# A change to a kernel

A Trainium2 kernel in Tile for eight cores. Each change is traced through the code before it is run; then its result is given, and at the end why.

## The inputs

From the reference program:

~~~python
kernel_name = 'mk_macaron_d1_jaxref_r8_aba1bb'
~~~

The reference program's inputs, by name, type and shape, before any split over the cores:

~~~text
L0_attn_x: bfloat16 [16, 256, 128]
L0_attn_w_q: bfloat16 [16, 128, 64]
L0_attn_w_k: bfloat16 [16, 128, 64]
L0_attn_w_v: bfloat16 [16, 128, 64]
L0_attn_w_o: bfloat16 [1024, 128]
L0_ffn_gate_weight: bfloat16 [8, 128]
L0_ffn_ln_gamma: bfloat16 [128]
L0_ffn_ln_beta: bfloat16 [128]
L0_ffn_wi: bfloat16 [8, 128, 512]
L0_ffn_wo: bfloat16 [8, 512, 128]
L0_ffn_conf_w1: bfloat16 [64, 128]
L0_ffn_conf_b1: bfloat16 [64]
L0_ffn_conf_w2: bfloat16 [1, 64]
L0_ffn_conf_b2: bfloat16 [1]
L0_ffn_comp_w: bfloat16 [1, 128]
L0_ffn_comp_b: bfloat16 [1]
~~~

## The kernel

This version passes the check below.

~~~python
import concourse.bass as bass
import concourse.tile as tile
from concourse import mybir
from concourse.libnrt import get_dma_mask_from_physical, logical_to_physical_core_id
from concourse.masks import make_identity
F32 = mybir.dt.float32
BF = mybir.dt.bfloat16
F16 = mybir.dt.float16
ALU = mybir.AluOpType
ACTF = mybir.ActivationFunctionType
AX = mybir.AxisListType
EPS = 1e-5
NE = 8
CAP = 256
NSLOT = 1024
LIM = 128
BIG = 16384.0
RLO, RHI = 1e-30, 1e30
I32 = mybir.dt.int32
ALL = [list(range(8))]
def input_shard_spec():
    return {"L0_attn_x": (("core_a", "core_b", "hbm"), None, None)}
def kernel(tc, ins, outs):
    nc = tc.nc
    ins = {k: v[tuple(slice(None) for _ in v.shape)] for k, v in ins.items()}
    outs = [o[tuple(slice(None) for _ in o.shape)] for o in outs]
    V, S, T, G = nc.vector, nc.scalar, nc.tensor, nc.gpsimd
    with (
        tc.sbuf_pool(name="cst", bufs=1) as cst,
        tc.sbuf_pool(name="wk", bufs=1) as wk,
        tc.sbuf_pool(name="rot", bufs=2) as rot,
        tc.psum_pool(name="pa", bufs=1) as pa,
        tc.psum_pool(name="pb", bufs=1) as pb,
        tc.manual_schedule(engines={mybir.EngineType.PE, mybir.EngineType.Activation, mybir.EngineType.DVE}),
    ):
        def psA(k, dtype=F32, w=1024):
            return pa.tile([128, w], dtype, name=f"psA{k}", tag=f"psA{k}", offset=4096 * k)
        def psE(k):
            return pa.tile([128, 512], F32, name=f"psE{k}", tag=f"psE{k}", offset=2048 * k)
        def psB(k, dtype=F32, w=512):
            return pb.tile([128, w], dtype, name=f"psB{k}", tag=f"psB{k}")
        X = wk.tile([128, 4, 128], BF, name="X")
        gw = cst.tile([10, 128], BF, name="gw")
        nc.sync.dma_start(out=X[:].rearrange("p (b r) h -> p b r h", b=2),
                          in_=ins["L0_attn_x"].rearrange("b (p r) h -> p b r h", r=2))
        nc.scalar.dma_start(out=gw[0:8, :], in_=ins["L0_ffn_gate_weight"])
        nc.scalar.dma_start(out=gw[8:9, :], in_=ins["L0_ffn_ln_gamma"].rearrange("(o h) -> o h", o=1))
        nc.sync.dma_start(out=gw[9:10, :], in_=ins["L0_ffn_ln_beta"].rearrange("(o h) -> o h", o=1))
        WI = cst.tile([128, NE, 512], BF, name="WI")
        WO = cst.tile([128, NE, 4, 128], BF, name="WO")
        nc.sync.dma_start(out=WI[:], in_=ins["L0_ffn_wi"].rearrange("e h i -> h e i"))
        nc.sync.dma_start(out=WO[:], in_=ins["L0_ffn_wo"].rearrange("e (p c) h -> p e c h", c=4))
        WQ = cst.tile([128, 16, 64], BF, name="WQ")
        WK = cst.tile([128, 16, 64], BF, name="WK")
        WV = cst.tile([128, 16, 64], BF, name="WV")
        WP = cst.tile([128, 8, 128], BF, name="WP")
        WIv = WI[:].rearrange("h e (i c) -> h e i c", c=4)
        S.preload_act_table_set("natural_log_exp_and_others")
        ones = cst.tile([128, 512], BF, name="ones")
        V.memset(ones[:], 1.0)
        eps1 = cst.tile([128, 1], F32, name="eps1")
        V.memset(eps1[:], EPS)
        eps2 = cst.tile([128, 1], F32, name="eps2")
        V.memset(eps2[:], EPS * EPS)
        pid = V.partition_id()
        idb = cst.tile([128, 128], BF, name="idb")
        make_identity(nc, idb[:])
        tie = cst.tile([128, NE], F32, name="tie")
        G.iota(tie[:], pattern=[[1, NE]], base=0, channel_multiplier=0, allow_small_or_imprecise_dtypes=True)
        us = cst.tile([128, 128], BF, name="us")
        G.affine_select(out=us[:], in_=ones[:, 0:128], pattern=[[1, 128]], compare_op=ALU.is_gt, fill=0.0,
                        base=0, channel_multiplier=-1)
        ui = cst.tile([128, 128], BF, name="ui")
        G.affine_select(out=ui[:], in_=ones[:, 0:128], pattern=[[1, 128]], compare_op=ALU.is_ge, fill=0.0,
                        base=0, channel_multiplier=-1)
        usb = cst.tile([128, 128], BF, name="usb")
        G.affine_select(out=usb[:], in_=us[:], pattern=[[1, 128]], compare_op=ALU.not_equal, fill=-BIG,
                        base=0, channel_multiplier=-1)
        c1 = cst.tile([128, 16], BF, name="c1")
        G.memset(c1[:], 1.0 / 128)
        bigc = cst.tile([128, 32], BF, name="bigc")
        G.memset(bigc[:], BIG / 128)
        ec = cst.tile([128, 2, 8], BF, name="ec")
        G.iota(ec[:], pattern=[[0, 2], [1, 8]], base=0, channel_multiplier=0, allow_small_or_imprecise_dtypes=True)
        class Moe:
            pass
        def warm(n, k, w=512):
            p = psB(k)
            for _ in range(n):
                T.matmul(p[:, 0:w], ones[:, 0:128], ones[:, 0:w], start=True, stop=True)
        def m_new(x, nm, banks=None):
            M = Moe()
            M.x, M.nm, M.bk = x, nm, banks
            for f in ("st", "mv", "r", "nb", "xn", "xnT", "mx", "oh", "base", "pl", "pr", "cnt", "rx", "pd"):
                setattr(M, f, {})
            M.rkd = []
            M.rkt = wk.tile([128, 4, 8], F32, name=nm + "rkt")
            M.gkt = wk.tile([128, 4], F32, name=nm + "gkt")
            M.slot = wk.tile([128, 4], F32, name=nm + "slot")
            M.dt = wk.tile([128, 4, 8], F32, name=nm + "dt")
            return M
        def tl(M, f, b, shape, dt=F32):
            if b in getattr(M, f):
                return getattr(M, f)[b]
            t = wk.tile(shape, dt, name=f"{M.nm}{f}{b}")
            getattr(M, f)[b] = t
            return t
        def m_stat(M, b, i):
            if i == 0:
                tl(M, "st", b, [128, 2, 6])
                tl(M, "mv", b, [128, 2, 2])
            V.bn_stats(out=M.st[b][:, i, :], in_=M.x[b][:, i, :])
            if i == 1:
                for k in range(2):
                    V.bn_aggr(out=M.mv[b][:, k, :], in_=M.st[b][:, k, :])
        def m_rs(M, b, two=True):
            a = wk.tile([128, 2], F32, name=f"{M.nm}a{b}")
            if two:
                S.activation(a[:], M.mv[b][:, :, 1], ACTF.Ln, scale=1.0 + EPS, bias=eps2[:])
            else:
                S.activation(a[:], M.mv[b][:, :, 1], ACTF.Ln, bias=eps1[:])
            S.activation(tl(M, "rx", b, [128, 2])[:], a[:], ACTF.Exp, scale=-0.5)
            if not two:
                M.r[b] = M.rx[b]
        def m_r1(M, b):
            a = wk.tile([128, 2], F32, name=f"{M.nm}a1{b}")
            S.activation(a[:], M.mv[b][:, :, 1], ACTF.Ln, bias=eps1[:])
            S.activation(tl(M, "r", b, [128, 2])[:], a[:], ACTF.Exp, scale=-0.5)
        def m_xn(M, b, engines):
            r, mv = M.rx[b], M.mv[b]
            xn = tl(M, "xn", b, [128, 2, 128], BF)
            if "S" in engines:
                nb = tl(M, "nb", b, [128, 2])
                V.scalar_tensor_tensor(out=nb[:], in0=mv[:, :, 0], scalar=-1.0, in1=r[:], op0=ALU.mult,
                                       op1=ALU.mult)
            for i in range(2):
                if engines[i] == "S":
                    S.activation(xn[:, i, :], M.x[b][:, i, :], ACTF.Identity, scale=r[:, i:i + 1],
                                 bias=nb[:, i:i + 1])
                else:
                    (V if engines[i] == "V" else G).tensor_scalar(
                        out=xn[:, i, :], in0=M.x[b][:, i, :], scalar1=mv[:, i, 0:1], scalar2=r[:, i:i + 1],
                        op0=ALU.subtract, op1=ALU.mult)
        def m_tr(M, b, k, on_act=False):
            pt = psB(k, BF, 1024)
            for i in range(2):
                T.transpose(pt[:, i * 128:(i + 1) * 128], M.xn[b][:, i, :], idb[:])
            xnT = tl(M, "xnT", b, [128, 256], BF)
            (S.copy if on_act else V.tensor_copy)(xnT[:], pt[:, 0:256])
        def mm(o, l, rr, st=False, last=False):
            T.matmul(o, l, rr, start=st, stop=last, skip_group_check=True)
        def m_logit(M, b, k):
            pl = M.pl[b] = psB(k)
            for i, g in enumerate((bh, bl)):
                mm(pl[:, 0:16], ones[:, 0:128], g[:].rearrange("p j e -> p (j e)"), st=i == 0)
            for i in range(2):
                for g in (gh, gl):
                    mm(pl[:, 8 * i:8 * i + 8], M.xnT[b][:, i * 128:(i + 1) * 128], g[:], last=g is gl)
        def b8(t2):
            return t2.unsqueeze(2).to_broadcast([128, 2, 8])
        def be(t8):
            return t8.unsqueeze(1).to_broadcast([128, 2, 8])
        def m_top(M, b):
            L = M.pl[b][:, 0:16].rearrange("p (j e) -> p j e", j=2)
            mx = tl(M, "mx", b, [128, 2])
            V.tensor_reduce(out=mx[:], in_=L, axis=AX.X, op=ALU.max)
            oh = tl(M, "oh", b, [128, 2, 8], BF)
            V.tensor_tensor(out=oh[:], in0=L, in1=b8(mx[:]), op=ALU.is_ge)
            d = M.dt[:, 2 * b:2 * b + 2, :]
            V.tensor_tensor(out=d, in0=L, in1=b8(mx[:]), op=ALU.subtract)
            S.activation(d, d, ACTF.Exp)
        def m_rank0(M, b, k):
            pr = M.pr[b] = psB(k)
            mm(pr[:, 0:32], ones[:, 0:128], bigc[:], st=True)
            mm(pr[:, 16:32].rearrange("p (j e) -> p j e", j=2), ones[:, 0:128], ec[:])
            mm(pr[:, 16:32], ones[:, 0:128], c1[:])
            if b == 1:
                for q in range(2):
                    mm(pr[:, 0:32].rearrange("p (g e) -> p g e", g=4), ones[:, 0:128],
                       M.oh[0][:, q, :].unsqueeze(1).to_broadcast([128, 4, 8]))
        def m_rank(M, b, k=None):
            pr = M.pr[b]
            oh = M.oh[b]
            both = pr[:, 0:32].rearrange("p (r j e) -> p r j e", r=2, j=2)
            mm(pr[:, 0:32].rearrange("p (r f) -> p r f", r=2), usb[:],
               oh[:].rearrange("p j e -> p (j e)").unsqueeze(1).to_broadcast([128, 2, 16]))
            mm(both[:, :, 0, :], us[:], be(oh[:, 1, :]))
            mm(both[:, :, 1, :], ui[:], be(oh[:, 0, :]), last=True)
            if b == 1:
                pc = psB(k)
                for q in range(4):
                    mm(pc[:, 0:8], ones[:, 0:128], M.oh[q // 2][:, q % 2, :], st=q == 0, last=q == 3)
                S.copy(tl(M, "cnt", 0, [128, 8])[:], pc[:, 0:8])
        def m_slot(M, b):
            pr = M.pr[b]
            m4 = wk.tile([128, 4], F32, name=f"{M.nm}sl{b}")
            V.tensor_reduce(out=m4[:], in_=pr[:, 0:32].rearrange("p (g e) -> p g e", g=4), axis=AX.X, op=ALU.min)
            if b == 1:
                M.over = wk.tile([128, 1], F32, name=M.nm + "ov")
                V.tensor_reduce(out=M.over[:], in_=M.cnt[0][:], axis=AX.X, op=ALU.max)
            V.scalar_tensor_tensor(out=M.slot[:, 2 * b:2 * b + 2], in0=m4[:, 0:2], scalar=float(LIM), in1=m4[:, 2:4],
                                   op0=ALU.is_lt, op1=ALU.mult)
            if b == 1:
                M.flag = wk.tile([128, 1], I32, name=M.nm + "flag")
                V.tensor_scalar(out=M.flag[:], in0=M.over[:], scalar1=float(LIM), scalar2=None, op0=ALU.is_gt)
                M.s16 = wk.tile([128, 4], F16, name=M.nm + "s16")
                V.tensor_copy(M.s16[:], M.slot[:])
        def m_rk(M, b):
            V.tensor_copy(M.rkt[:, 2 * b:2 * b + 2, :], M.pr[b][:, 0:16].rearrange("p (j e) -> p j e", j=2))
        def m_base(M, b):
            hr = wk.tile([128, 2, 2], F32, name=f"{M.nm}hr{b}")
            G.tensor_scalar(out=hr[:, 0, :], in0=M.r[b][:, 0:2], scalar1=0.5, scalar2=1.0, op0=ALU.mult, op1=ALU.add)
            G.tensor_tensor(out=hr[:, 1, :], in0=M.mv[b][:, :, 0], in1=M.r[b][:, 0:2], op=ALU.mult)
            G.tensor_scalar(out=hr[:, 1, :], in0=hr[:, 1, :], scalar1=-0.5, scalar2=None, op0=ALU.mult)
            base = tl(M, "base", b, [128, 2, 128])
            for i in range(2):
                G.tensor_scalar(out=base[:, i, :], in0=M.x[b][:, i, :], scalar1=hr[:, 0, i:i + 1],
                                scalar2=hr[:, 1, i:i + 1], op0=ALU.mult, op1=ALU.add)
        def m_dsel(M, hf, j, eng=V):
            eng.tensor_scalar(out=M.D[:, hf, j, :], in0=iota[:, hf * 512:(hf + 1) * 512],
                            scalar1=M.slot[:, j:j + 1], scalar2=None, op0=ALU.is_equal)
        def m_disp(M, hf, j):
            if j == 0:
                M.pd[hf] = psB(M.bk[hf])
            T.matmul(M.pd[hf][:], M.xn[j // 2][:, j % 2, :], M.D[:, hf, j, :], start=j == 0, stop=j == 3)
        def second(M):
            r2 = wk.tile([128, 4, 8], F32, name="o_r2", tag="o_r2")
            for b in range(2):
                rb = r2[:, 2 * b:2 * b + 2, :]
                V.tensor_scalar(out=rb, in0=M.rkt[:, 2 * b:2 * b + 2, :], scalar1=float(LIM - 1), scalar2=0.0, op0=ALU.subtract,
                                op1=ALU.max)
                V.tensor_tensor(out=rb, in0=rb, in1=M.oh[b][:], op=ALU.mult)
            with tc.For_i(0, NE, 1) as e:
                s2 = wk.tile([128, 4], F32, name="o_s2", tag="o_s2")
                V.tensor_copy(s2[:], r2[:, :, bass.ds(e, 1)].rearrange("p j o -> p (j o)"))
                D2 = wk.tile([128, 4, 128], BF, name="o_D2", tag="o_D2")
                p2 = psB(M.bk[2])
                c2 = psA(1, BF, 2048)
                for j in range(4):
                    V.tensor_scalar(out=D2[:, j, :], in0=iota[:, 0:128], scalar1=s2[:, j:j + 1], scalar2=None,
                                    op0=ALU.is_equal)
                    T.matmul(p2[:, 0:128], M.xn[j // 2][:, j % 2, :], D2[:, j, :], start=j == 0, stop=j == 3)
                for j in range(4):
                    T.transpose(c2[:, j * 128:(j + 1) * 128], D2[:, j, :], idb[:])
                C2 = wk.tile([128, 512], BF, name="o_C2", tag="o_C2")
                V.tensor_copy(C2[:], c2[:, 0:512])
                X2 = wk.tile([128, 128], BF, name="o_X2", tag="o_X2")
                V.tensor_scalar(out=X2[:], in0=p2[:, 0:128], scalar1=gam, scalar2=bet, op0=ALU.mult, op1=ALU.add)
                wi2 = wk.tile([128, 512], BF, name="o_wi", tag="o_wi")
                V.tensor_copy(wi2[:], WI[:, bass.ds(e, 1), :].rearrange("h o i -> h (o i)"))
                wo2 = wk.tile([128, 4, 128], BF, name="o_wo", tag="o_wo")
                V.tensor_copy(wo2[:], WO[:, bass.ds(e, 1), :, :].rearrange("p o c h -> p (o c) h"))
                wi2v = wi2[:].rearrange("h (i c) -> h i c", c=4)
                h2 = psA(0)
                for c in range(4):
                    T.matmul(h2[:, c * 128:(c + 1) * 128], wi2v[:, :, c], X2[:], start=True, stop=True)
                H2 = wk.tile([128, 4, 128], BF, name="o_H2", tag="o_H2")
                S.activation(H2[:].rearrange("p c t -> p (c t)"), h2[:, 0:512], ACTF.Gelu)
                o2 = p2[:, 128:256]
                for c in range(4):
                    T.matmul(o2, H2[:, c, :], wo2[:, c, :], start=c == 0, stop=c == 3)
                e2 = wk.tile([128, 128], BF, name="o_e2", tag="o_e2")
                V.tensor_copy(e2[:], o2)
                q2 = h2
                for j in range(4):
                    T.matmul(q2[:, j * 128:(j + 1) * 128], C2[:, j * 128:(j + 1) * 128], e2[:], start=True, stop=True)
                for j in range(4):
                    V.scalar_tensor_tensor(out=M.base[j // 2][:, j % 2, :], in0=q2[:, j * 128:(j + 1) * 128],
                                           scalar=M.gkt[:, j:j + 1], in1=M.base[j // 2][:, j % 2, :], op0=ALU.mult, op1=ALU.add)
        def m_alloc(M):
            M.D = wk.tile([128, 2, 4, 512], BF, name="D", tag="D")
            M.XT = [wk.tile([128, w], BF, name=f"XT{i}", tag=f"XT{i}") for i, w in enumerate((256, 256, 256, 256))]
            M.C = wk.tile([128, NE, 512], BF, name="C", tag="C")
        def m_main(M, emit, done, last=False):
            nm = M.nm
            D, XT, C = M.D, M.XT, M.C
            cnt = M.cnt[0]
            every = wk.tile([128, 8, 8], F32, name=nm + "every")
            with tc.collective(replica_groups=ALL, shared_outs=[every[:]], sems=1) as cc:
                (rs,) = cc.sems
                cc.remote_dma_broadcast_einops(every[:], cnt[:], remote_sem=rs, repeat="R p e -> S p R e")
                cc.wait_inc(rs, 16, acquire=[every[:]])
            S.preload_act_table(ACTF.Gelu)
            phs, eos, pos = {}, {}, {}
            sm = wk.tile([128, 4], F32, name=nm + "sm")
            off = wk.tile([128, 8], F32, name=nm + "off")
            em = wk.tile([128, 8, 8], F32, name=nm + "em")
            wt = wk.tile([128, 4], F32, name=nm + "wt")
            gr = wk.tile([128, 4, 8], F32, name=nm + "gr")
            def onehots(k):
                for e in (2 * k, 2 * k + 1):
                    V.tensor_scalar(out=C[:, e, :], in0=bc[:], scalar1=pidx[:, e:e + 1], scalar2=None, op0=ALU.is_equal)
            def gates(k):
                if k == 0:
                    V.tensor_reduce(out=sm[:], in_=M.dt[:], axis=AX.X, op=ALU.add)
                    V.tensor_tensor(out=em[:], in0=every[:].rearrange("p r e -> p e r"),
                                    in1=mask[:].unsqueeze(1).to_broadcast([128, 8, 8]), op=ALU.mult)
                elif k == 1:
                    V.reciprocal(wt[:], sm[:])
                    V.tensor_reduce(out=off[:], in_=em[:], axis=AX.X, op=ALU.add)
                elif k == 2:
                    V.tensor_tensor(out=gr[:], in0=M.rkt[:], in1=off[:].unsqueeze(1).to_broadcast([128, 4, 8]),
                                    op=ALU.add)
                    V.tensor_scalar(out=gr[:], in0=gr[:], scalar1=float(CAP), scalar2=0.5, op0=ALU.is_lt, op1=ALU.mult)
                else:
                    V.tensor_reduce(out=M.gkt[:], in_=gr[:], axis=AX.X, op=ALU.add)
                    V.tensor_tensor(out=M.gkt[:], in0=M.gkt[:], in1=wt[:], op=ALU.mult)
            def ffn1(e):
                ph = phs[e] = psE(e % 4)
                for c in range(4):
                    T.matmul(ph[:, c * 128:(c + 1) * 128], WIv[:, e, :, c], XT[e // 2][:, (e % 2) * 128:(e % 2 + 1) * 128],
                             start=True, stop=True)
                H = Hs[e] = rot.tile([128, 4, 128], BF, name="H", bufs=6)
                S.activation(H[:].rearrange("p c t -> p (c t)"), ph[:], ACTF.Gelu)
            Hs = {}
            def ffn2(e):
                if e % 2 == 0:
                    pos[e // 2] = psB(M.bk[2 + e // 2 % 2])
                po = pos[e // 2]
                for c in range(4):
                    T.matmul(po[:, (e % 2) * 128:(e % 2 + 1) * 128], Hs[e][:, c, :], WO[:, e, c, :],
                             start=c == 0, stop=c == 3)
            def evac(k):
                eo = eos[k] = rot.tile([128, 256], BF, name="eo", bufs=3)
                V.tensor_copy(eo[:], pos[k][:, 0:256])
            def disp(js, hf):
                js = [j for j in js if (hf, j) not in done]
                for j in js:
                    m_dsel(M, hf, j)
                return js
            for j in disp(range(4), 0):
                m_disp(M, 0, j)
            pbc = psB(M.bk[3], F16, 1024)
            for j in range(4):
                T.transpose(pbc[:, j * 128:(j + 1) * 128], M.s16[:, j:j + 1].to_broadcast([128, 128]), id16[:])
            bc = wk.tile([128, 512], F16, name=nm + "bc")
            for b in range(2):
                if b not in M.rkd:
                    m_rk(M, b)
            more = nc.values_load(M.flag[0:1, 0:1], min_val=0, max_val=1)
            def xt(k):
                S.activation(XT[k][:], M.pd[0][:, k * 256:(k + 1) * 256], ACTF.Identity, scale=gam, bias=bet)
            xt(0)
            for b in range(2):
                if b not in M.base:
                    m_base(M, b)
            with tc.If(more > 0):
                for k in range(4):
                    gates(k)
                second(M)
            js = disp(range(4), 1)
            for j in js[:2]:
                m_disp(M, 1, j)
            xt(1)
            ffn1(0)
            for j in js[2:]:
                m_disp(M, 1, j)
            ffn1(1)
            V.tensor_copy(bc[:], pbc[:, 0:512])
            onehots(0)
            for k in (2, 3):
                V.tensor_scalar(out=XT[k][:], in0=M.pd[1][:, (k - 2) * 256:(k - 1) * 256], scalar1=gam, scalar2=bet,
                                op0=ALU.mult, op1=ALU.add)
            ffn1(2)
            ffn1(3)
            onehots(1)
            ffn2(0)
            ffn1(4)
            ffn2(1)
            ffn1(5)
            evac(0)
            onehots(2)
            ffn2(2)
            ffn1(6)
            ffn2(3)
            ffn1(7)
            gates(0)
            evac(1)
            gates(1)
            onehots(3)
            pcs = [psB(M.bk[0]), psB(M.bk[1])]
            def comb(k, b):
                for i in range(2):
                    for a in range(2):
                        j = 2 * b + i
                        T.matmul(pcs[b][:, i * 128:(i + 1) * 128], C[:, 2 * k + a, j * 128:(j + 1) * 128],
                                 eos[k][:, a * 128:(a + 1) * 128], start=(k == 0 and a == 0 and i == 0),
                                 stop=(k == 3 and a == 1), skip_group_check=True)
            comb(0, 0)
            comb(0, 1)
            ffn2(4)
            ffn2(5)
            evac(2)
            gates(2)
            ffn2(6)
            ffn2(7)
            evac(3)
            gates(3)
            comb(1, 0)
            comb(1, 1)
            comb(2, 0)
            comb(3, 0)
            comb(2, 1)
            comb(3, 1)
            if not last:
                S.preload_act_table_set("natural_log_exp_and_others")
            for b in range(2):
                for i in range(2):
                    emit(2 * b + i, pcs[b][:, i * 128:(i + 1) * 128], M.gkt[:, 2 * b + i:2 * b + i + 1], M.base[b][:, i, :])
        M1 = m_new([X[:, 0:2, :], X[:, 2:4, :]], "m1", (1, 3, 2, 0))
        for j in range(4):
            m_stat(M1, j // 2, j % 2)
        pgw = psB(0, BF, 1024)
        T.transpose(pgw[:, 0:10], gw[:], idb[0:10, 0:10])
        gate10 = cst.tile([128, 10], F32, name="gate10")
        S.copy(gate10[:], pgw[:, 0:10])
        gate, gam, bet = gate10[:, 0:8], gate10[:, 8:9], gate10[:, 9:10]
        gg = cst.tile([128, 8], F32, name="gg")
        G.tensor_scalar(out=gg[:], in0=gate, scalar1=gam, scalar2=None, op0=ALU.mult)
        gh = cst.tile([128, 8], BF, name="gh")
        gl = cst.tile([128, 8], BF, name="gl")
        G.tensor_copy(gh[:], gg[:])
        G.tensor_tensor(out=gl[:], in0=gg[:], in1=gh[:], op=ALU.subtract)
        bg = cst.tile([128, 8], F32, name="bg")
        G.tensor_scalar(out=bg[:], in0=gate, scalar1=bet, scalar2=None, op0=ALU.mult)
        G.tensor_scalar(out=tie[:], in0=tie[:], scalar1=-(2.0 ** -24), scalar2=None, op0=ALU.mult)
        G.tensor_tensor(out=bg[:], in0=bg[:], in1=tie[:], op=ALU.add)
        bh = cst.tile([128, 2, 8], BF, name="bh")
        bl = cst.tile([128, 2, 8], BF, name="bl")
        bgb = bg[:].unsqueeze(1).to_broadcast([128, 2, 8])
        G.tensor_copy(bh[:], bgb)
        G.tensor_tensor(out=bl[:], in0=bgb, in1=bh[:], op=ALU.subtract)
        m_rs(M1, 0)
        m_rs(M1, 1)
        iota = cst.tile([128, NSLOT], F16, name="iota")
        G.iota(iota[:], pattern=[[1, NSLOT]], base=1, channel_multiplier=0, allow_small_or_imprecise_dtypes=True)
        id16 = cst.tile([128, 128], F16, name="id16")
        G.tensor_copy(id16[:], idb[:])
        pidx = cst.tile([128, NE], F32, name="pidx")
        G.iota(pidx[:], pattern=[[128, NE]], base=1, channel_multiplier=1, allow_small_or_imprecise_dtypes=True)
        mtab = cst.tile([128, 8, 8], F32, name="mtab")
        G.memset(mtab[:], 1.0)
        G.affine_select(out=mtab[:], in_=mtab[:], pattern=[[1, 8], [-1, 8]], compare_op=ALU.is_gt, fill=0.0,
                        base=0, channel_multiplier=0)
        vaug = wk.tile([128, 4, 16, 65], BF, name="vaug")
        G.memset(vaug[:, :, :, 64:65], 1.0)
        m_xn(M1, 0, "VS")
        m_xn(M1, 1, "VS")
        m_r1(M1, 0)
        m_r1(M1, 1)
        warm(4, 3)
        m_tr(M1, 0, 1)
        m_tr(M1, 1, 2)
        warm(1, 3)
        m_logit(M1, 0, 0)
        m_logit(M1, 1, 1)
        m_rank0(M1, 0, 3)
        m_top(M1, 0)
        m_top(M1, 1)
        warm(1, 2)
        m_rank(M1, 0)
        m_rank0(M1, 1, 2)
        m_rank(M1, 1, 0)
        warm(3, 1)
        mask = cst.tile([128, 8], F32, name="mask")
        V.tensor_copy(mask[:], mtab[:, bass.ds(pid, 1), :].rearrange("p a r -> p (a r)"))
        m_slot(M1, 0)
        m_rk(M1, 0)
        M1.rkd.append(0)
        m_slot(M1, 1)
        for w, src in ((WQ, ins["L0_attn_w_q"].rearrange("h d k -> d h k")),
                       (WK, ins["L0_attn_w_k"].rearrange("h d k -> d h k")),
                       (WV, ins["L0_attn_w_v"].rearrange("h d k -> d h k")),
                       (WP, ins["L0_attn_w_o"].rearrange("(c p) d -> p c d", p=128))):
            V.memset(w[0:1, 0, 0:1], 0.0)
            nc.sync.dma_start(out=w[:], in_=src)
        m_alloc(M1)
        x1 = [wk.tile([128, 2, 128], F32, name=f"x1{b}") for b in range(2)]
        A = m_new(x1, "at")
        def emit1(j, pcj, wkj, basej):
            b, i = divmod(j, 2)
            V.scalar_tensor_tensor(out=x1[b][:, i, :], in0=pcj, scalar=wkj, in1=basej, op0=ALU.mult, op1=ALU.add)
            if i == 1:
                if b == 1:
                    m_xn(A, 0, "VS")
                m_stat(A, b, 0)
                m_stat(A, b, 1)
                m_rs(A, b, two=False)
        m_main(M1, emit1, ())
        base2 = {}
        x2 = [wk.tile([128, 2, 128], F32, name=f"x2{b}") for b in range(2)]
        QK = wk.tile([128, 16, 512], BF, name="QK")
        wqf = WQ[:].rearrange("d h k -> d (h k)")
        wkf = WK[:].rearrange("d h k -> d (h k)")
        wvf = WV[:].rearrange("d h k -> d (h k)")
        def a_base(b):
            hr = wk.tile([128, 2, 2], F32, name=f"athr{b}")
            G.tensor_scalar(out=hr[:, 0, :], in0=A.r[b][:, 0:2], scalar1=1.0, scalar2=None, op0=ALU.add)
            G.tensor_tensor(out=hr[:, 1, :], in0=A.mv[b][:, :, 0], in1=A.r[b][:, 0:2], op=ALU.mult)
            G.tensor_scalar(out=hr[:, 1, :], in0=hr[:, 1, :], scalar1=-1.0, scalar2=None, op0=ALU.mult)
            bs = base2[b] = wk.tile([128, 2, 128], F32, name=f"base2{b}")
            for i in range(2):
                G.tensor_scalar(out=bs[:, i, :], in0=x1[b][:, i, :], scalar1=hr[:, 0, i:i + 1],
                                scalar2=hr[:, 1, i:i + 1], op0=ALU.mult, op1=ALU.add)
        def vproj(j, hf):
            p = psB(3)
            T.matmul(p[:], A.xnT[j // 2][:, (j % 2) * 128:(j % 2 + 1) * 128], wvf[:, hf * 512:(hf + 1) * 512],
                     start=True, stop=True)
            S.copy(vaug[:, j, hf * 8:(hf + 1) * 8, 0:64], p[:].rearrange("p (h k) -> p h k", h=8))
        def qkproj(u):
            b, hp = divmod(u, 8)
            p = psB(0 if u == 0 else 2)
            ps = (p, psB(1) if u == 0 else p)
            for i, w in enumerate((wqf, wkf)):
                T.matmul(ps[i][:, i * 256:(i + 1) * 256], w[:, hp * 128:(hp + 1) * 128], A.xnT[b][:], start=True,
                         stop=True)
            if u == 0:
                V.tensor_copy(QK[:, u, 0:256], ps[0][:, 0:256])
                S.copy(QK[:, u, 256:512], ps[1][:, 256:512])
            else:
                V.tensor_copy(QK[:, u, :], p[:])
        PTs, zns, zts, paccs = {}, {}, {}, {}
        rcs = wk.tile([128, 16, 4], F32, name="rcs")
        def score(u):
            ps = psA(u % 2)
            for mi in range(2):
                for a in range(2):
                    T.matmul(ps[:, a * 512 + mi * 256:a * 512 + mi * 256 + 256],
                             QK[64 * a:64 * a + 64, u, 256 + mi * 128:256 + mi * 128 + 128],
                             QK[64 * a:64 * a + 64, u, 0:256], start=True, stop=True)
            PT = PTs[u] = rot.tile([128, 2, 2, 256], BF, name="PT", bufs=3)
            S.activation(PT[:].rearrange("p a m q -> p (a m q)"), ps[:], ACTF.Exp, scale=0.125)
        def pv(u, mid=None):
            b, hp = divmod(u, 8)
            PT = PTs[u]
            pz = psB(u % 2)
            for qt in range(2):
                for a in range(2):
                    o = (qt * 2 + a) * 65
                    for mi in range(2):
                        T.matmul(pz[:, o:o + 65], PT[:, a, mi, qt * 128:(qt + 1) * 128],
                                 vaug[:, 2 * b + mi, 2 * hp + a, :], start=mi == 0, stop=mi == 1)
            pzv = pz[:, 0:260].rearrange("p (g k) -> p g k", g=4)
            rc = rcs[:, u, :]
            V.reciprocal(rc, pzv[:, :, 64])
            if mid:
                mid()
            if hp % 2 == 0:
                zns[u // 2] = rot.tile([128, 2, 256], BF, name="zn", bufs=3)
            V.tensor_tensor(out=zns[u // 2][:, :, (hp % 2) * 128:(hp % 2 + 1) * 128].rearrange(
                                "p q (a k) -> p q a k", a=2),
                            in0=pzv[:, :, 0:64].rearrange("p (q a) k -> p q a k", q=2),
                            in1=rc.rearrange("p (q a) -> p q a", q=2).unsqueeze(3).to_broadcast([128, 2, 2, 64]),
                            op=ALU.mult)
        def ztr(g, k, on_act=False):
            pzt = psB(k, BF, 1024)
            for qt in range(2):
                for c in range(2):
                    T.transpose(pzt[:, (qt * 2 + c) * 128:(qt * 2 + c + 1) * 128],
                                zns[g][:, qt, c * 128:(c + 1) * 128], idb[:])
            zT = zts[g] = rot.tile([128, 512], BF, name="zT", bufs=6)
            (S.copy if on_act else V.tensor_copy)(zT[:], pzt[:, 0:512])
        def zproj(g):
            b, k = divmod(g, 4)
            if k == 0:
                paccs[b] = psB(0 if b else 2)
            po = paccs[b]
            for qt in range(2):
                for c in range(2):
                    mm(po[:, qt * 128:(qt + 1) * 128], zts[g][:, (qt * 2 + c) * 128:(qt * 2 + c + 1) * 128],
                       WP[:, 2 * k + c, :], st=k == 0 and c == 0 and qt == 0, last=k == 3 and c == 1)
        M3 = m_new(x2, "m3", (0, 3, 2, 1))
        fin = [wk.tile([128, 7, 256], BF, name=f"fin{b}") for b in range(2)]
        def clear_fin(k):
            for f in fin:
                V.memset(f[0:1, k, 0:1], 0.0)
                G.memset(f[:, k, :], 0.0)
        def zout(b, *its):
            for i in its or range(2):
                V.tensor_tensor(out=x2[b][:, i, :], in0=paccs[b][:, i * 128:(i + 1) * 128], in1=base2[b][:, i, :],
                                op=ALU.add)
        def attn_max():
            QKF = QK[:].rearrange("p u t -> p (u t)")
            VF = vaug[:].rearrange("p j h k -> p j (h k)")
            Z2 = wk.tile([128, 4, 1024], BF, name="g_Z")
            with tc.For_i(0, 8, 1) as hp:
                qk = wk.tile([128, 2, 512], BF, name="g_q", tag="g_q")
                vd = wk.tile([128, 4, 130], BF, name="g_v", tag="g_v")
                for b in range(2):
                    V.tensor_copy(qk[:, b, :], QKF[:, bass.ds(hp * 512 + b * 4096, 512)])
                V.tensor_copy(vd[:], VF[:, :, bass.ds(hp * 130, 130)])
                for b in range(2):
                    for a in range(2):
                        for qt in range(2):
                            p = slice(64 * a, 64 * a + 64)
                            ps = psB(2)
                            T.matmul(ps[:, 0:256], qk[p, b, qt * 128:qt * 128 + 128],
                                     qk[p, b, 256:512], start=True, stop=True)
                            nm = wk.tile([128, 1], F32, name="g_nm", tag="g_nm")
                            V.tensor_reduce(out=nm[:], in_=ps[:, 0:256], axis=AX.X, op=ALU.max)
                            V.tensor_scalar(out=nm[:], in0=nm[:], scalar1=-0.125, scalar2=None, op0=ALU.mult)
                            P = wk.tile([128, 256], BF, name="g_P", tag="g_P")
                            S.activation(P[:], ps[:, 0:256], ACTF.Exp, scale=0.125, bias=nm[:])
                            pt = psB(3, BF, 1024)
                            for mi in range(2):
                                T.transpose(pt[:, mi * 128:(mi + 1) * 128], P[:, mi * 128:(mi + 1) * 128], idb[:])
                            PT = wk.tile([128, 256], BF, name="g_PT", tag="g_PT")
                            V.tensor_copy(PT[:], pt[:, 0:256])
                            pz = psB(0)
                            for mi in range(2):
                                T.matmul(pz[:, 0:65], PT[:, mi * 128:(mi + 1) * 128],
                                         vd[:, 2 * b + mi, a * 65:a * 65 + 65],
                                         start=mi == 0, stop=mi == 1)
                            rc = wk.tile([128, 1], F32, name="g_rc", tag="g_rc")
                            V.reciprocal(rc[:], pz[:, 64:65])
                            V.tensor_scalar(out=Z2[:, 2 * b + qt, bass.ds(hp * 128 + a * 64, 64)],
                                            in0=pz[:, 0:64], scalar1=rc[:], scalar2=None, op0=ALU.mult)
            for j in range(4):
                zt = wk.tile([128, 1024], BF, name="g_zt", tag="g_zt")
                pt = psB(3, BF, 1024)
                for c in range(8):
                    T.transpose(pt[:, c * 128:(c + 1) * 128], Z2[:, j, c * 128:(c + 1) * 128], idb[:])
                V.tensor_copy(zt[:], pt[:])
                po = psB(0)
                for c in range(8):
                    T.matmul(po[:, 0:128], zt[:, c * 128:(c + 1) * 128], WP[:, c, :], start=c == 0, stop=c == 7)
                V.tensor_tensor(out=x2[j // 2][:, j % 2, :], in0=po[:, 0:128], in1=base2[j // 2][:, j % 2, :], op=ALU.add)
        m_xn(A, 1, "GG")
        warm(8, 0)
        m_tr(A, 0, 2)
        warm(1, 3)
        qkproj(0)
        vproj(0, 0)
        qkproj(1)
        score(0)
        vproj(1, 0)
        qkproj(2)
        a_base(0)
        a_base(1)
        mids = {1: (0, 1), 3: (1, 1), 5: (2, 0), 7: (3, 0), 9: (2, 1), 11: (3, 1)}
        todo = {
            2: [lambda: clear_fin(0), lambda: clear_fin(1)],
            4: [lambda: clear_fin(2)],
            5: [lambda: clear_fin(3)],
            6: [lambda: clear_fin(4)],
            7: [lambda: clear_fin(5)],
            8: [lambda: clear_fin(6)],
            13: [lambda: zproj(0), lambda: zproj(1)],
            14: [lambda: zproj(2), lambda: zproj(3)],
            15: [lambda: m_alloc(M3)],
        }
        for u in range(16):
            if u + 1 < 16:
                score(u + 1)
            if u in mids:
                vproj(*mids[u])
            def mid():
                if u >= 4 and u % 2 == 0:
                    ztr((u - 4) // 2, 3)
                if u == 2:
                    m_tr(A, 1, 3)
                if u + 3 < 16:
                    qkproj(u + 3)
                if u == 15:
                    zout(0, 0)
            if u > 0:
                pv(u - 1, mid)
            else:
                mid()
            for f in todo.get(u, ()):
                f()
        inr = wk.tile([128, 64], BF, name="inr")
        aflag = wk.tile([128, 1], I32, name="aflag")
        def in_range(k):
            rcf = rcs[:].rearrange("p u g -> p (u g)")
            if k == 0:
                return V.tensor_scalar(out=inr[:], in0=rcf, scalar1=RLO, scalar2=None, op0=ALU.is_ge)
            V.scalar_tensor_tensor(out=inr[:], in0=rcf, scalar=RHI, in1=inr[:], op0=ALU.is_le, op1=ALU.mult)
        pv(15, lambda: zout(0, 1))
        ztr(6, 3, True)
        in_range(0)
        m_stat(M3, 0, 0)
        in_range(1)
        m_stat(M3, 0, 1)
        m_rs(M3, 0)
        zproj(4)
        ztr(7, 3)
        zproj(5)
        pok = psB(1)
        T.matmul(pok[:, 0:64], ones[:, 0:128], inr[:], start=True, stop=True)
        lowest = wk.tile([128, 1], F32, name="lowest")
        V.tensor_reduce(out=lowest[:], in_=pok[:, 0:64], axis=AX.X, op=ALU.min)
        m_xn(M3, 0, "VG")
        V.tensor_scalar(out=aflag[:], in0=lowest[:], scalar1=127.5, scalar2=None, op0=ALU.is_lt)
        m_r1(M3, 0)
        m_base(M3, 0)
        zproj(6)
        zproj(7)
        zout(1)
        m_tr(M3, 0, 2, True)
        warm(4, 1)
        m_stat(M3, 1, 0)
        m_stat(M3, 1, 1)
        m_rs(M3, 1)
        unsafe = nc.values_load(aflag[0:1, 0:1], min_val=0, max_val=1)
        with tc.If(unsafe > 0):
            attn_max()
            for b in range(2):
                m_stat(M3, b, 0)
                m_stat(M3, b, 1)
                m_rs(M3, b)
            m_xn(M3, 0, "SG")
            m_tr(M3, 0, 2)
            m_r1(M3, 0)
            m_base(M3, 0)
        m_logit(M3, 0, 2)
        m_rank0(M3, 0, 3)
        m_xn(M3, 1, "VS")
        m_top(M3, 0)
        warm(1, 0)
        m_tr(M3, 1, 1)
        m_rank(M3, 0)
        m_r1(M3, 1)
        warm(1, 0)
        m_rank0(M3, 1, 2)
        m_slot(M3, 0)
        m_logit(M3, 1, 1)
        warm(2, 0)
        m_top(M3, 1)
        m_dsel(M3, 0, 0)
        m_rank(M3, 1, 1)
        m_disp(M3, 0, 0)
        warm(2, 1)
        m_slot(M3, 1)
        m_dsel(M3, 0, 1)
        m_disp(M3, 0, 1)
        x3 = [wk.tile([128, 2, 128], BF, name=f"x3{b}") for b in range(2)]
        def emit3(j, pcj, wkj, basej):
            V.scalar_tensor_tensor(out=x3[j // 2][:, j % 2, :], in0=pcj, scalar=wkj, in1=basej, op0=ALU.mult, op1=ALU.add)
        m_main(M3, emit3, ((0, 0), (0, 1)), last=True)
        o = outs[0].rearrange("(r b) (p a) h -> p r b (a h)", b=2, a=2)
        with tc.collective(replica_groups=ALL, shared_outs=[fin[0][:], fin[1][:]], sems=2) as cc:
            for arm in tc.SwitchCoreId([mybir.EngineType.Pool], n=128):
                rank = arm.logical % 8
                phys = [logical_to_physical_core_id(arm.logical - rank + q) for q in range(8)]
                masks = [get_dma_mask_from_physical(phys[q], phys[0]) for q in range(8)]
                if rank:
                    for b in range(2):
                        cc.remote_dma(fin[b][:, rank - 1, :], x3[b][:].rearrange("p j h -> p (j h)"),
                                      remote_sem=cc.sems[b], pid=phys[0] % 8, routing_id=arm.pa.rid,
                                      dma_engine_mask=masks[rank])
                else:
                    cc.wait_entry_barrier(synchronizes=[fin[0][:], fin[1][:]])
                    for b in range(2):
                        cc.wait_inc(cc.sems[b], sum(bin(m).count("1") for m in masks[1:]), acquire=[fin[b][:]])
        for b in range(2):
            nc.scalar.dma_start(out=o[:, 0, b], in_=x3[b][:].rearrange("p a h -> p (a h)"))
        for b in range(2):
            nc.sync.dma_start(out=o[:, 1:8, b], in_=fin[b][:])
~~~

## The check

Each version is built for the chip and then run in the instruction-level simulator with its race detector on. The run must end, and the outputs must be finite and agree with the reference within bounds. A version can fail by a data race, a semaphore race, a deadlock, NaN or inf, wrong values, a read of memory that it has not written, or a refusal by the build. The simulator fills memory that was never written with NaN and refuses most reads of bytes that still belong to an earlier tile. Tile gives a tile its slot at its first write; tiles of one tag take their slots in the order in which the code first writes them, while other ready work may be reordered; a deadlock over slots is found when the kernel is built.

## Change 1, to the kernel above

~~~diff
--- before.py
+++ after.py
@@ -76,9 +76,9 @@
         usb = cst.tile([128, 128], BF, name="usb")
         G.affine_select(out=usb[:], in_=us[:], pattern=[[1, 128]], compare_op=ALU.not_equal, fill=-BIG,
                         base=0, channel_multiplier=-1)
-        c1 = cst.tile([128, 16], BF, name="c1")
+        c1 = cst.tile([128, 32], BF, name="c1")
         G.memset(c1[:], 1.0 / 128)
-        bigc = cst.tile([128, 32], BF, name="bigc")
+        bigc = cst.tile([128, 64], BF, name="bigc")
         G.memset(bigc[:], BIG / 128)
         ec = cst.tile([128, 2, 8], BF, name="ec")
         G.iota(ec[:], pattern=[[0, 2], [1, 8]], base=0, channel_multiplier=0, allow_small_or_imprecise_dtypes=True)
@@ -91,12 +91,15 @@
         def m_new(x, nm, banks=None):
             M = Moe()
             M.x, M.nm, M.bk = x, nm, banks
-            for f in ("st", "mv", "r", "nb", "xn", "xnT", "mx", "oh", "base", "pl", "pr", "cnt", "rx", "pd"):
+            for f in ("st", "mv", "r", "nb", "xn", "xnT", "mx", "base", "pl", "pr", "cnt", "rx", "pd"):
                 setattr(M, f, {})
             M.rkd = []
+            M.flag = None
             M.rkt = wk.tile([128, 4, 8], F32, name=nm + "rkt")
             M.gkt = wk.tile([128, 4], F32, name=nm + "gkt")
             M.slot = wk.tile([128, 4], F32, name=nm + "slot")
+            M.oht = wk.tile([128, 4, 8], BF, name=nm + "oh")
+            M.oh = [M.oht[:, 0:2, :], M.oht[:, 2:4, :]]
             M.dt = wk.tile([128, 4, 8], F32, name=nm + "dt")
             return M
         def tl(M, f, b, shape, dt=F32):
@@ -164,16 +167,16 @@
             L = M.pl[b][:, 0:16].rearrange("p (j e) -> p j e", j=2)
             mx = tl(M, "mx", b, [128, 2])
             V.tensor_reduce(out=mx[:], in_=L, axis=AX.X, op=ALU.max)
-            oh = tl(M, "oh", b, [128, 2, 8], BF)
-            V.tensor_tensor(out=oh[:], in0=L, in1=b8(mx[:]), op=ALU.is_ge)
+            oh = M.oh[b]
+            V.tensor_tensor(out=oh, in0=L, in1=b8(mx[:]), op=ALU.is_ge)
             d = M.dt[:, 2 * b:2 * b + 2, :]
             V.tensor_tensor(out=d, in0=L, in1=b8(mx[:]), op=ALU.subtract)
             S.activation(d, d, ACTF.Exp)
         def m_rank0(M, b, k):
             pr = M.pr[b] = psB(k)
-            mm(pr[:, 0:32], ones[:, 0:128], bigc[:], st=True)
+            mm(pr[:, 0:32], ones[:, 0:128], bigc[:, 0:32], st=True)
             mm(pr[:, 16:32].rearrange("p (j e) -> p j e", j=2), ones[:, 0:128], ec[:])
-            mm(pr[:, 16:32], ones[:, 0:128], c1[:])
+            mm(pr[:, 16:32], ones[:, 0:128], c1[:, 0:16])
             if b == 1:
                 for q in range(2):
                     mm(pr[:, 0:32].rearrange("p (g e) -> p g e", g=4), ones[:, 0:128],
@@ -183,14 +186,11 @@
             oh = M.oh[b]
             both = pr[:, 0:32].rearrange("p (r j e) -> p r j e", r=2, j=2)
             mm(pr[:, 0:32].rearrange("p (r f) -> p r f", r=2), usb[:],
-               oh[:].rearrange("p j e -> p (j e)").unsqueeze(1).to_broadcast([128, 2, 16]))
+               oh.rearrange("p j e -> p (j e)").unsqueeze(1).to_broadcast([128, 2, 16]))
             mm(both[:, :, 0, :], us[:], be(oh[:, 1, :]))
             mm(both[:, :, 1, :], ui[:], be(oh[:, 0, :]), last=True)
             if b == 1:
-                pc = psB(k)
-                for q in range(4):
-                    mm(pc[:, 0:8], ones[:, 0:128], M.oh[q // 2][:, q % 2, :], st=q == 0, last=q == 3)
-                S.copy(tl(M, "cnt", 0, [128, 8])[:], pc[:, 0:8])
+                m_count(M, k)
         def m_slot(M, b):
             pr = M.pr[b]
             m4 = wk.tile([128, 4], F32, name=f"{M.nm}sl{b}")
@@ -201,10 +201,60 @@
             V.scalar_tensor_tensor(out=M.slot[:, 2 * b:2 * b + 2], in0=m4[:, 0:2], scalar=float(LIM), in1=m4[:, 2:4],
                                    op0=ALU.is_lt, op1=ALU.mult)
             if b == 1:
+                m_flag(M)
+                M.s16 = wk.tile([128, 4], F16, name=M.nm + "s16")
+                V.tensor_copy(M.s16[:], M.slot[:])
+        def m_count(M, k):
+            pc = psB(k)
+            for q in range(4):
+                mm(pc[:, 0:8], ones[:, 0:128], M.oht[:, q, :], st=q == 0, last=q == 3)
+            S.copy(tl(M, "cnt", 0, [128, 8])[:], pc[:, 0:8])
+        def m_gate2(M, kl, kr, kc):
+            pl = psB(kl)
+            for i, g in enumerate((bh, bl)):
+                mm(pl[:, 0:32].rearrange("p (g e) -> p g e", g=4), ones[:, 0:128],
+                   g[:, 0, :].unsqueeze(1).to_broadcast([128, 4, 8]), st=i == 0)
+            for j in range(4):
+                for g in (gh, gl):
+                    mm(pl[:, 8 * j:8 * j + 8], M.xnT[j // 2][:, (j % 2) * 128:(j % 2 + 1) * 128], g[:], last=g is gl)
+            pr = psB(kr)
+            mm(pr[:, 0:64], ones[:, 0:128], bigc[:], st=True)
+            mm(pr[:, 32:64].rearrange("p (g e) -> p g e", g=4), ones[:, 0:128],
+               ec[:, 0, :].unsqueeze(1).to_broadcast([128, 4, 8]))
+            mm(pr[:, 32:64], ones[:, 0:128], c1[:])
+            L = pl[:, 0:32].rearrange("p (j e) -> p j e", j=4)
+            mx = wk.tile([128, 4], F32, name=M.nm + "mx")
+            V.tensor_reduce(out=mx[:], in_=L, axis=AX.X, op=ALU.max)
+            mxb = mx[:].unsqueeze(2).to_broadcast([128, 4, 8])
+            V.tensor_tensor(out=M.oht[:], in0=L, in1=mxb, op=ALU.is_ge)
+            V.tensor_tensor(out=M.dt[:], in0=L, in1=mxb, op=ALU.subtract)
+            S.activation(M.dt[:], M.dt[:], ACTF.Exp)
+            warm(1, kc)
+            R = pr[:, 0:64].rearrange("p (r b j e) -> p r b j e", r=2, b=2, j=2)
+            O = M.oht[:].rearrange("p (b j) e -> p b j e", b=2)
+            mm(pr[:, 0:64].rearrange("p (r f) -> p r f", r=2), usb[:],
+               M.oht[:].rearrange("p j e -> p (j e)").unsqueeze(1).to_broadcast([128, 2, 32]))
+            for b in range(2):
+                mm(R[:, :, b, 0, :], us[:], be(O[:, b, 1, :]))
+                mm(R[:, :, b, 1, :], ui[:], be(O[:, b, 0, :]))
+            for r in range(2):
+                for q in range(2):
+                    mm(R[:, r, 1, :, :], ones[:, 0:128], be(O[:, 0, q, :]), last=r == q == 1)
+            m_count(M, kc)
+            m8 = wk.tile([128, 8], F32, name=M.nm + "m8")
+            V.tensor_reduce(out=m8[:], in_=pr[:, 0:64].rearrange("p (g e) -> p g e", g=8), axis=AX.X, op=ALU.min)
+            M.over = wk.tile([128, 1], F32, name=M.nm + "ov")
+            V.tensor_copy(M.rkt[:], pr[:, 0:32].rearrange("p (j e) -> p j e", j=4))
+            V.scalar_tensor_tensor(out=M.slot[:], in0=m8[:, 0:4], scalar=float(LIM), in1=m8[:, 4:8],
+                                   op0=ALU.is_lt, op1=ALU.mult)
+            V.tensor_reduce(out=M.over[:], in_=M.cnt[0][:], axis=AX.X, op=ALU.max)
+            M.s16 = wk.tile([128, 4], F16, name=M.nm + "s16")
+            V.tensor_copy(M.s16[:], M.slot[:])
+            M.rkd = [0, 1]
+        def m_flag(M):
+            if M.flag is None:
                 M.flag = wk.tile([128, 1], I32, name=M.nm + "flag")
                 V.tensor_scalar(out=M.flag[:], in0=M.over[:], scalar1=float(LIM), scalar2=None, op0=ALU.is_gt)
-                M.s16 = wk.tile([128, 4], F16, name=M.nm + "s16")
-                V.tensor_copy(M.s16[:], M.slot[:])
         def m_rk(M, b):
             V.tensor_copy(M.rkt[:, 2 * b:2 * b + 2, :], M.pr[b][:, 0:16].rearrange("p (j e) -> p j e", j=2))
         def m_base(M, b):
@@ -229,7 +279,7 @@
                 rb = r2[:, 2 * b:2 * b + 2, :]
                 V.tensor_scalar(out=rb, in0=M.rkt[:, 2 * b:2 * b + 2, :], scalar1=float(LIM - 1), scalar2=0.0, op0=ALU.subtract,
                                 op1=ALU.max)
-                V.tensor_tensor(out=rb, in0=rb, in1=M.oh[b][:], op=ALU.mult)
+                V.tensor_tensor(out=rb, in0=rb, in1=M.oh[b], op=ALU.mult)
             with tc.For_i(0, NE, 1) as e:
                 s2 = wk.tile([128, 4], F32, name="o_s2", tag="o_s2")
                 V.tensor_copy(s2[:], r2[:, :, bass.ds(e, 1)].rearrange("p j o -> p (j o)"))
@@ -321,7 +371,7 @@
                     T.matmul(po[:, (e % 2) * 128:(e % 2 + 1) * 128], Hs[e][:, c, :], WO[:, e, c, :],
                              start=c == 0, stop=c == 3)
             def evac(k):
-                eo = eos[k] = rot.tile([128, 256], BF, name="eo", bufs=3)
+                eo = eos[k] = rot.tile([128, 256], BF, name="eo", bufs=4)
                 V.tensor_copy(eo[:], pos[k][:, 0:256])
             def disp(js, hf):
                 js = [j for j in js if (hf, j) not in done]
@@ -337,6 +387,7 @@
             for b in range(2):
                 if b not in M.rkd:
                     m_rk(M, b)
+            m_flag(M)
             more = nc.values_load(M.flag[0:1, 0:1], min_val=0, max_val=1)
             def xt(k):
                 S.activation(XT[k][:], M.pd[0][:, k * 256:(k + 1) * 256], ACTF.Identity, scale=gam, bias=bet)
@@ -374,10 +425,9 @@
             ffn1(6)
             ffn2(3)
             ffn1(7)
+            evac(1)
             gates(0)
-            evac(1)
             gates(1)
-            onehots(3)
             pcs = [psB(M.bk[0]), psB(M.bk[1])]
             def comb(k, b):
                 for i in range(2):
@@ -386,22 +436,20 @@
                         T.matmul(pcs[b][:, i * 128:(i + 1) * 128], C[:, 2 * k + a, j * 128:(j + 1) * 128],
                                  eos[k][:, a * 128:(a + 1) * 128], start=(k == 0 and a == 0 and i == 0),
                                  stop=(k == 3 and a == 1), skip_group_check=True)
-            comb(0, 0)
-            comb(0, 1)
             ffn2(4)
             ffn2(5)
             evac(2)
-            gates(2)
+            onehots(3)
+            comb(0, 0)
             ffn2(6)
             ffn2(7)
             evac(3)
+            gates(2)
             gates(3)
-            comb(1, 0)
-            comb(1, 1)
-            comb(2, 0)
-            comb(3, 0)
-            comb(2, 1)
-            comb(3, 1)
+            for b in range(2):
+                for k in range(4):
+                    if b or k:
+                        comb(k, b)
             if not last:
                 S.preload_act_table_set("natural_log_exp_and_others")
             for b in range(2):
@@ -410,6 +458,7 @@
         M1 = m_new([X[:, 0:2, :], X[:, 2:4, :]], "m1", (1, 3, 2, 0))
         for j in range(4):
             m_stat(M1, j // 2, j % 2)
+        warm(6, 3)
         pgw = psB(0, BF, 1024)
         T.transpose(pgw[:, 0:10], gw[:], idb[0:10, 0:10])
         gate10 = cst.tile([128, 10], F32, name="gate10")
@@ -444,30 +493,17 @@
                         base=0, channel_multiplier=0)
         vaug = wk.tile([128, 4, 16, 65], BF, name="vaug")
         G.memset(vaug[:, :, :, 64:65], 1.0)
-        m_xn(M1, 0, "VS")
-        m_xn(M1, 1, "VS")
+        m_xn(M1, 0, "VV")
+        m_xn(M1, 1, "VV")
         m_r1(M1, 0)
         m_r1(M1, 1)
-        warm(4, 3)
+        warm(3, 3)
         m_tr(M1, 0, 1)
         m_tr(M1, 1, 2)
-        warm(1, 3)
-        m_logit(M1, 0, 0)
-        m_logit(M1, 1, 1)
-        m_rank0(M1, 0, 3)
-        m_top(M1, 0)
-        m_top(M1, 1)
-        warm(1, 2)
-        m_rank(M1, 0)
-        m_rank0(M1, 1, 2)
-        m_rank(M1, 1, 0)
-        warm(3, 1)
         mask = cst.tile([128, 8], F32, name="mask")
         V.tensor_copy(mask[:], mtab[:, bass.ds(pid, 1), :].rearrange("p a r -> p (a r)"))
-        m_slot(M1, 0)
-        m_rk(M1, 0)
-        M1.rkd.append(0)
-        m_slot(M1, 1)
+        m_gate2(M1, 0, 3, 2)
+        warm(2, 1)
         for w, src in ((WQ, ins["L0_attn_w_q"].rearrange("h d k -> d h k")),
                        (WK, ins["L0_attn_w_k"].rearrange("h d k -> d h k")),
                        (WV, ins["L0_attn_w_v"].rearrange("h d k -> d h k")),
@@ -482,7 +518,7 @@
             V.scalar_tensor_tensor(out=x1[b][:, i, :], in0=pcj, scalar=wkj, in1=basej, op0=ALU.mult, op1=ALU.add)
             if i == 1:
                 if b == 1:
-                    m_xn(A, 0, "VS")
+                    m_xn(A, 0, "VV")
                 m_stat(A, b, 0)
                 m_stat(A, b, 1)
                 m_rs(A, b, two=False)
~~~

### Trace

1. The diff, hunk by hunk.
 - `c1` grows from 16 to 32 columns, `bigc` from 32 to 64.
 - `m_new`: "oh" leaves the dict list; `M.flag = None`; new tile `M.oht` [128,4,8] BF, with `M.oh` as two slices of it.
 - `m_top`, `m_rank0`, `m_rank`: use the slices; constants cut to 32 and 16 columns; the count moves to `m_count`.
 - `m_slot`: flag moves to `m_flag`. New `m_count`, `m_gate2`, `m_flag`.
 - `second`: `M.oh[b]` without `[:]`.
 - `evac`: tag eo, bufs 3 to 4.
 - `m_main`: calls `m_flag`; reorders `evac(1)`, `gates`, `onehots(3)` and the combs.
 - Prologue: `warm(6, 3)`; "VV" for "VS"; M1's gating becomes `m_gate2(M1, 0, 3, 2)`; `mask` is copied earlier; `warm(2, 1)`.
 - `emit1`: `m_xn(A, 0, "VV")`.

2. Constants. `m_rank0` for M3 takes `bigc[:, 0:32]` into `pr[:, 0:32]` and `c1[:, 0:16]` into 16 columns; widths agree. Both memsets cover the whole tile. Growth is some tens of bytes per partition.

3. `M.oh`. Are all users content with a slice? `M.oh[0][:, q, :]` gives [128,8]; `oh.rearrange("p j e -> p (j e)")` merges contiguous dims to 16; `be(oh[:, 1, :])` gives [128,2,8]. For M3, `m_top` writes rows 0:2 for b=0 and 2:4 for b=1 before `m_rank` reads them. `m_count` reads `oht[:, 0..3, :]` only at b == 1, after both halves. A's `oht` is neither written nor read.

4. Logits in `m_gate2`. Bank 0 receives `bh` with start over columns 0:32, so bits are cleared for the bank and set for 32 columns. `bl` then accumulates. j=0 adds gh and gl into 0:8, j=3 into 24:32, using `xnT[1]` columns 128:256. Every column already has its bit set, so all of these add. The rhs `g[:, 0, :]` broadcast is [128,4,8], 32 columns, and both halves of `bh` carry the same `bgb`, so the bias is unchanged. The earlier tile of bank 0, `pgw`, was read by `S.copy(gate10...)`, from which gh itself derives.

5. Ranks. Bank 3: `bigc` with start over 0:64 gives 128·128 = 16384 everywhere. Columns 32:64 add 128·e from `ec[:, 0, :]`, then 128/128 = 1. The layout is (r, b, j, e), so group 5 (r=1, b=0, j=1) sits at 40:48. The `usb` matmul writes [128,2,32] from `oht` broadcast over r: -16384 on the own expert, plus the strict prefix. b=0: `R[:, :, 0, 0, :]` at 0:8 and 32:40 takes `us` on row 1; `R[:, :, 0, 1, :]` takes `ui` on row 0. b=1 repeats this at 16 and 48. Then r=0 and r=1 with q=0,1 add both first-block totals to `R[:, r, 1, :, :]`, 16 columns each. The old code did the same sums in two banks. `last=r == q == 1` holds only at r=1, q=1. No second start touches bank 3 meanwhile: `warm(1, kc)` and the count are in bank 2. The Trainium skill's PSUM page says a later start in the same bank and quadrant would clear these bits; none occurs.

6. Outputs. `m8` is the minimum over 8 groups of 8; `m8[:, 0:4]` is the rank, `m8[:, 4:8]` is 128e+1+rank. For expert 3, rank 5: 5 < 128, slot 390, which matches `iota` with base=1. Rank 130 gives 0, as before. `rkt` copies `pr[:, 0:32]` with four groups of 8, the order that the two `m_rk` copies gave. `M.rkd = [0, 1]` skips `m_rk`, so the unset `M.pr` of M1 is never indexed. Each Vector instruction takes one PSUM tensor input: in `L` against `mxb`, the second is SBUF.

7. Does any bank tenancy make a cycle? Bank 2 holds the second `m_tr` tile, whose reader is a Vector copy placed before `mx`; then warm, then `pc`, read by `S.copy`. PE order is logits, bias, warm, ranks, count; DVE order is `mx`, `oht`, `dt`, then `m8`; ACT order is Exp, then the cnt copy; `over` comes after that copy. Each waits only on work earlier in the others' lists. In `m_main`, pd[0] takes bank 1 after `warm(2, 1)`, pd[1] bank 3 after `m8` and `rkt`, pbc bank 0 after `dt`, pos[0] bank 2 after cnt. No edge points backwards.

8. Flag. For M1 `m_gate2` writes `M.over`; `m_flag` in `m_main` writes `flag` just before `values_load`. For M3 `m_slot` at b == 1 calls it after `over`, and the second call finds it not None. One writer, before the read.

9. "VV". Neither `m_xn` path needs `nb` then, and `nb[:, i:i + 1]` is read only under "S". `rx` and `mv` are written by `m_rs` and `m_stat` earlier. In `emit1`, `rx` of A's b=0 was issued at j=1, and ACT needs only `mv[0]` for it. `M.r` comes from `m_r1` before `m_base`.

10. `mask` moved up: `mtab` is written by GpSimd in code above, and `pid` at the start. GpSimd's prior work depends on `gate10`, which ACT copies after a PE transpose; neither needs the mask. It is read first in `gates(0)`.

11. Do the delayed combs starve eo? `eos[0]` is now read by `comb(0, 1)`, after `evac(3)`. Four eo tiles are then live and bufs=4 holds them. M3's first eo reuses a slot whose readers, M1's combs, precede it on PE. The extra buffer costs 512 bytes, small growth.

12. Comb order. The loop yields (1,0),(2,0),(3,0),(0,1),(1,1),(2,1),(3,1), with (0,0) issued earlier: all eight, once each. `start` falls at (0,0) and (0,1) for i=0, a=0; i=1 finds clear bits and overwrites. Between comb(0,0) and comb(1,0), ffn2(6) and ffn2(7) start groups in bank `bk[3]`, not `bk[0]`. `onehots(3)` precedes the first read of C rows 6 and 7 in comb(3,0).

13. `evac(1)` before `gates(0)`: pos[1] is complete after ffn2(3). `ffn2(6)` takes bank `bk[3]` after that evac. `evac(2)` needs ffn2(5), which needs H of 5 and no DVE work beyond `evac(0)`, so DVE waiting there is not circular. gates 0 to 3 keep their order, and `gkt` is ready before `emit`.

14. Weighing. No step left a fault. The riskiest new access is the merged accumulation in bank 3, closed by `mm(pr[:, 0:64], ones[:, 0:128], bigc[:], st=True)`, which sets every column that later adds. The late read of `eos[0]` is closed by bufs=4. A pass is expected.

Verdict before the run: it passes the check (chance of passing: 88 in 100).

### Result

The version passed the check.

## Why change 1 passed

A near version deadlocked:

~~~text
concourse.bass_interp.DeadlockException: Deadlock detected!
Tile eo_575 (needed by I-576, InstTensorCopy from kernel.py::375) is waiting for a slot of tag 'eo' (without tag= or offset=, a tile's tag is its name) of pool 'rot' (bufs=3); all of that tag's slots are held by eo_514, eo_541, eo_558.
If the tiles on a line above must be live at the same time, raise bufs= for their tag or give some of them another tag.
Core 0, ins I-577, InstTensorTensor from kernel.py::352 deadlocked waiting for instruction I-576, InstTensorCopy from kernel.py::375 to start in instruction I-577
[cut]
~~~

From that version to this one:

~~~diff
--- before.py
+++ after.py
@@ -372,5 +372,5 @@
                              start=c == 0, stop=c == 3)
             def evac(k):
-                eo = eos[k] = rot.tile([128, 256], BF, name="eo", bufs=3)
+                eo = eos[k] = rot.tile([128, 256], BF, name="eo", bufs=4)
                 V.tensor_copy(eo[:], pos[k][:, 0:256])
             def disp(js, hf):
~~~

The near version breaks at the tag `eo`. The change runs all remaining combs of half 0 before half 1, so `comb(0, 1)`, the last reader of `eos[0]`, now comes after `comb(1, 0)`, `comb(2, 0)` and `comb(3, 0)`, and after `evac(3)`. Before the change `comb(0, 0)` and `comb(0, 1)` both stood ahead of `evac(2)`, so `eos[0]` was free by `evac(3)` and three slots were enough.

Now eos 0 to 3 must be live together. `bufs=4` gives each a slot. With `bufs=3` the near version's message shows `eo_575` waiting while `eo_514`, `eo_541` and `eo_558` hold every slot. Likely these are `eos[3]` and `eos[0]` to `eos[2]`. The cycle follows from the code: `evac(3)` needs the slot of `eos[0]`; that slot needs `comb(0, 1)`; with PE listed in `tc.manual_schedule`, this follows `comb(3, 0)`, which reads `eos[3]`. The waiting InstTensorTensor I-577 is likely the first instruction of `gates(2)`, which stands right after `evac(3)`.

The rule, that a tile waits until a slot of its tag is free, comes from the message. The only line that differs between the two versions is the `bufs=` one.

On a chip. No chip run of this version is shown, and a pass in the simulator leaves that open.

The trace in hindsight. The forecast was right. Step 11 decided it: `eos[0]` is read by `comb(0, 1)` after `evac(3)`, four eo tiles are live, `bufs=4` holds them; the near version confirms that three do not. Recounted: group 5 is columns 40:48, slot 390 is 128·3+1+5, and eight combs are issued once each. The pass also settles the merged ranks in bank 3, the single flag write and the earlier `mask` copy, under the simulator only. Step 14 ranked bank 3 as riskiest, above the eo slots, though it named both; the near version's failure was in the slots. No step rested on left-out lines.

To carry over. When a reorder moves the last reader of a rotating tile past the writes of later tiles of its tag, count the tiles live at once and compare that with `bufs=` for the tag.
